# Transformer decoder layer: self-attention, cross-attention and low-rank feed-forward

A Trainium2 kernel in raw Bass, and a series of changes to it. Each change is traced through the code, then its result is given.

The kernel runs a decoder layer over B batches as a software pipeline: in each step one batch is `early` (normalise and project), one `mid` (score maxima), one `late` (scores, exponentials, attention) and one `post` (output projection, cross-attention). Every engine runs the same sequence of `between` and `heads` calls from `steps`, unrolled at both ends and looped in the middle, and the feed-forward part then runs over pairs of batches. Projected queries and keys are cut into high, middle and low parts, and the sync engine's transfers stack these per head into `qs` and `ks`, two buffers each, chosen by batch parity. The eight PSUM banks are shared between stages. All ordering comes from counting semaphores together with each engine's own program order.

## The inputs

The reference program's inputs, by name, type and shape:

~~~text
x: float32 [8, 256, 256]
ctx_1024: float32 [8, 120, 256]
mask_BxS2_bf0: bool [8, 120]
mask_BxS2_bk1: bool [8, 120]
L0_attn_Wq: float32 [256, 256]
L0_attn_bq: float32 [256]
L0_attn_Wk: float32 [256, 256]
L0_attn_bk: float32 [256]
L0_attn_Wv: float32 [256, 256]
L0_attn_bv: float32 [256]
L0_attn_Wo: float32 [256, 256]
L0_attn_bo: float32 [256]
L0_xattn_U_w: float32 [256, 256]
L0_xattn_D_param: float32 [1, 256]
L0_ffn_U1: float32 [256, 64]
L0_ffn_V1: float32 [64, 1024]
L0_ffn_b1: float32 [1024]
L0_ffn_U2: float32 [1024, 64]
L0_ffn_V2: float32 [64, 256]
L0_ffn_b2: float32 [256]
~~~

## The kernel

This version passes the check below. Parts that the changes do not touch are left out, as marked.

~~~python
from contextlib import ExitStack
import numpy as np
import concourse.bass as bass
from concourse import mybir
ALU = mybir.AluOpType
ACT = mybir.ActivationFunctionType
AX = mybir.AxisListType
F32 = mybir.dt.float32
F32R = mybir.dt.float32r
BF16 = mybir.dt.bfloat16
U8 = mybir.dt.uint8
P = 128
EPS = 1e-5
MASKED = -3.0e38
Q_PARTS = (0, 0, 0, 1, 1, 2)
K_PARTS = (0, 1, 2, 0, 1, 0)
class Batch:
    def __init__(self, b, parity, turn):
        self.b, self.parity, self.turn = b, parity, turn
def batch_at(pair, k):
    return Batch(2 * pair + k, k % 2, pair + k // 2)
def decoder_layer(nc, io):
    B, S, D = io["x"].shape
    SC = io["ctx"].shape[1]
    NT, NC = S // P, D // P
    H, DH = 16, D // 16
    HC = H // NC
    HG = 4
    NG = H // HG
    W = 32
    F = io["b1"].shape[0] * io["b1"].shape[1]
    NF = F // P
    R = io["u1"].shape[-1]
    NP = len(Q_PARTS)
    KR = NP * DH
    KM = KR + 3
    SCALE = float(DH) ** -0.5
    FT = 2 * NT
    FN = FT * P
    LOADS = {"u1": 2, "v1": 2, "attention": 3, "ffn": 5}
    assert S == 2 * P and D == 2 * P and R == 64 and H % HG == 0 and B % 2 == 0
    ctx = ExitStack()
    with ctx:
        def sb(name, shape, dt=F32):
            return ctx.enter_context(nc.sbuf_tensor(name, shape, dt))
        def sem(name):
            return ctx.enter_context(nc.semaphore(name))
# ... lines 48 to 101 left out
        bank = [ctx.enter_context(nc.psum_tensor(f"bank{i}", [P, 512], F32)) for i in range(8)]
        def chunks(t):
            return bank[t][:, :].rearrange("p (c n) -> p c n", c=2)
        w_in = {n: sem(n + "_loaded") for n in (*weights, "bq", "bk", "bv", "attention", "ffn")}
# ... lines 106 to 129 left out
        low_ps, low_h, low_ok = sem("low_in_psum"), sem("low_high"), sem("low_ready")
        hid_ps, gel_ok, gel_used, r2_ok = (sem(n) for n in ("hidden_in_psum", "gelu_ready", "gelu_used", "rank2_ready"))
        out_ps, b2_added, y_ok, stored = sem("ffn_in_psum"), sem("b2_added"), sem("y_ready"), sem("stored")
        def wait(eng, s, n):
            if not (isinstance(n, int) and n <= 0):
                eng.wait_ge(s, n)
        PAIRS = B // 2
        block = ctx.enter_context(nc.Block())
        def steps(eng, between, heads, last):
            def at(b):
                return [batch_at(0, b + d) if 0 <= b + d < B else None for d in range(4)]
            for b in range(-3, 0):
                between(*at(b))
                heads(*at(b))
            whole = (B - 3) // 2
            with eng.Fori(0, whole) as pair:
                for k in range(2):
                    now = [batch_at(pair, k + d) for d in range(4)]
                    between(*now)
                    heads(*now)
            for b in range(2 * whole, B - 1):
                between(*at(b))
                heads(*at(b))
            between(*at(B - 1))
            last(at(B - 1)[0])
        @block.sync
        def _(sp):
            sp.dma_start(xres[:, 0:1], io["x"][0:1].rearrange("b (t p) d -> p b t d", p=P)).then_inc(x_in[0], 16)
            for n in ("wq", "wk", "wv"):
                sp.dma_start(weights[n][0][:], io[n].rearrange("(c p) n -> p c n", p=P)).then_inc(w_in[n], 16)
            sp.dma_start(xres[:, 1:2], io["x"][1:2].rearrange("b (t p) d -> p b t d", p=P)).then_inc(x_in[1], 16)
            for n in ("uw", "wo"):
                sp.dma_start(weights[n][0][:], io[n].rearrange("(c p) n -> p c n", p=P)).then_inc(w_in[n], 16)
            sp.dma_start(xres[:, 2:B], io["x"][2:B].rearrange("b (t p) d -> p b t d", p=P)).then_inc(x_in[2], 16)
            for half in range(2):
                sp.dma_start(weights["u1"][0][:, :, half * R:(half + 1) * R], io["u1"].rearrange("(c p) n -> p c n", p=P)).then_inc(w_in["u1"], 16)
                sp.dma_start(weights["v1"][0][half * R:(half + 1) * R, :], io["v1"]).then_inc(w_in["v1"], 16)
                sp.dma_start(v2[half * R:(half + 1) * R, :], io["v2"]).then_inc(w_in["ffn"], 16)
            sp.dma_start(u2[:], io["u2"].rearrange("(f p) n -> p f n", p=P)).then_inc(w_in["ffn"], 16)
            sp.dma_start(b1[:], io["b1"]).then_inc(w_in["ffn"], 16)
            sp.dma_start(b2[:], io["b2"].partition_broadcast(P)).then_inc(w_in["ffn"], 16)
            cuts = (("k", 0, part_h), ("q", 0, part_h), ("q", 1, part_m), ("q", 2, part_l), ("k", 1, part_m), ("k", 2, part_l))
            stacks = {"q": (qp, Q_PARTS, qs), "k": (kp, K_PARTS, ks)}
            def stack(e, half):
                for n, level, done in cuts:
                    parts, which, dst = stacks[n]
                    if half == 0:
                        sp.wait_ge(done[n], e.b + 1)
                    for row in (i for i, w in enumerate(which) if w == level):
                        sp.dma_start(
                            dst[e.parity][row * DH:(row + 1) * DH, half * H // 2:(half + 1) * H // 2].rearrange("r (h c) s -> r h (c s)", c=NC),
                            parts[e.parity][half * P // 2:(half + 1) * P // 2, level].rearrange("p c s -> p (c s)")).then_inc(stacked[e.parity][half], 16)
            def heads(post, late, mid, early):
                if early:
                    stack(early, 0)
                if post and mid:
                    sp.wait_ge(pv_ps, post.b + 1)
                    sp.dma_start(cbuf[mid.parity][:], io["ctx"][mid.b]).then_inc(c_in[mid.parity], 16)
            def between(post, late, mid, early):
                if mid:
                    if post:
                        sp.wait_ge(sc_ps, H * (post.b + 1))
                    stack(mid, 1)
            steps(sp, between, heads, lambda post: None)
            def store(b):
                sp.wait_ge(y_ok, b + 1)
                sp.dma_start(io["out"][bass.ds(b, 1)].rearrange("b (t p) d -> p b t d", p=P), xres[:, bass.ds(b, 1)]).then_inc(stored, 16)
            with sp.Fori(0, B) as b:
                store(b)
            sp.wait_ge(stored, 16 * B)
        @block.gpsimd
        def _(pool):
            pool.memset(ident[:], 0.0).then_inc(ident_ok, 1)
            pool.memset(ident_bf[:], 0.0).then_inc(ident_ok, 1)
            pool.memset(minus_half[:], -0.5).then_inc(const_ok, 1)
            pool.memset(eps_sb[:], EPS).then_inc(const_ok, 1)
            pool.wait_ge(ident_ok, 2)
            for m in (ident, ident_bf):
                pool.affine_select(out=m[:], in_=m[:], compare_op=ALU.not_equal, fill=1.0, base=0,
                                   pattern=[[-1, P]], channel_multiplier=1).then_inc(ident_ok, 1)
            pool.wait_ge(const_ok, 2)
            pool.wait_ge(ident_ok, 4)
            def rstd_of(ln, n, tiles):
                pool.wait_ge(ln_mv[ln], n + 1)
                pool.tensor_tensor(var_eps[ln][:, 0:tiles], mv[ln][:, 0:tiles, 1], eps_sb[:, 0:tiles], ALU.add).then_inc(ln_var[ln], 1)
                pool.wait_ge(ln_var[ln], n + 1)
                pool.tensor_tensor(rstd[ln][:, 0:tiles], var_eps[ln][:, 0:tiles], minus_half[:, 0:tiles], ALU.pow).then_inc(ln_rstd[ln], 1)
            def cut(n, whole, rest, parts, e, low_part):
                if not low_part:
                    pool.wait_ge(full[n], e.b + 1)
                    pool.wait_ge(part_h[n], e.b + 1)
                    pool.tensor_tensor(rest[:], whole[:], parts[e.parity][:, 0], ALU.subtract).then_inc(rest1[n], 1)
                else:
                    pool.wait_ge(part_m[n], e.b + 1)
                    pool.tensor_tensor(parts[e.parity][:, 2], rest[:], parts[e.parity][:, 1], ALU.subtract).then_inc(part_l[n], 1)
            def heads(post, late, mid, early):
                if post:
                    rstd_of(1, post.b, NT)
                if late:
                    if isinstance(late.b, int) and late.b == 0:
                        pool.wait_ge(w_in["attention"], 16 * LOADS["attention"])
                    pool.wait_ge(ln_done[0], late.b + 1)
                    pool.tensor_tensor(xres[:, late.b], xres[:, late.b], bo[:, None, :].to_broadcast([P, NT, D]), ALU.add).then_inc(bo_added, 1)
                if early:
                    cut("q", qf, qr, qp, early, False)
                    cut("q", qf, qr, qp, early, True)
                    cut("k", kf, kr, kp, early, False)
                    cut("k", kf, kr, kp, early, True)
                if late and not mid:
                    for i in range(2):
                        rstd_of(2, i, FT)
            def between(post, late, mid, early):
                if early:
                    rstd_of(0, early.b, NT)
            def ffn(i, post, more):
                if post:
                    rstd_of(1, post.b, NT)
                elif more:
                    rstd_of(2, i + 1, FT)
                pool.wait_ge(ln_done[2], i + 1)
                pair = xres[:, bass.ds(2 * i, 2)].rearrange("p b t d -> p (b t) d")
                pool.tensor_tensor(pair, pair, b2[:, None, :].to_broadcast([P, FT, D]), ALU.add).then_inc(b2_added, 1)
            def ffn_first(post):
                pool.wait_ge(w_in["ffn"], 16 * LOADS["ffn"])
                ffn(0, post, True)
            steps(pool, between, heads, ffn_first)
            with pool.Fori(1, PAIRS - 1) as i:
                ffn(i, None, True)
            ffn(PAIRS - 1, None, False)
        @block.vector
        def _(dve):
            def fill_buffers():
                for i in range(2):
                    dve.memset(vsb[i][:], 0.0).then_inc(v_zero, 1)
                dve.memset(smax_p[:], 0.0).then_inc(v_zero, 1)
                dve.wait_ge(v_zero, 3)
                for i in range(2):
                    dve.memset(vsb[i][:, :, :, DH:DH + 1], 1.0).then_inc(v_zero, 1)
            def weight_low(n, order=tuple(weights)):
                whole, high, lo = weights[n]
                dve.wait_ge(w_high, order.index(n) + 1)
                dve.tensor_tensor(lo[:], whole[:], high[:].bitcast(F32), ALU.subtract).then_inc(w_low, 1)
            def norm_stats(ln, n, x, tiles):
                for t in range(tiles):
                    last = dve.bn_stats(stats[ln][:, t], x[:, t])
                last.then_inc(ln_stats[ln], 1)
                dve.wait_ge(ln_stats[ln], n + 1)
                dve.memset(wait_pad[:], 0.0)
                for t in range(tiles):
                    last = dve.bn_aggr(mv[ln][:, t], stats[ln][:, t])
                last.then_inc(ln_mv[ln], 1)
            def norm_apply(ln, n, x, y, tiles):
                dve.wait_ge(ln_rstd[ln], n + 1)
                for t in range(tiles):
                    last = dve.tensor_scalar(y[:, t], x[:, t], mv[ln][:, t, 0:1], rstd[ln][:, t:t + 1], ALU.subtract, ALU.mult)
                last.then_inc(ln_done[ln], 1)
            def low_part(ps, parts, high_ok, lo_ok, n):
                dve.wait_ge(high_ok, n + 1)
                dve.tensor_tensor(parts[1][:], ps, parts[0][:].bitcast(F32), ALU.subtract).then_inc(lo_ok, 1)
            def maximum(mid, h):
                dve.wait_ge(max_ps, H * mid.b + h + 1)
                dve.tensor_reduce(smax[:, :, h], chunks(h % 2), AX.X, ALU.max).then_inc(max_read, 1)
            def post_uq(p):
                dve.wait_ge(uq_ps, p.b + 1)
                for c in range(NC):
                    last = dve.tensor_scalar(uqT[:, c], bank[7][:, 256 + c * SC:256 + (c + 1) * SC], 0.0, dpar[:, c:c + 1], ALU.max, ALU.mult)
                last.then_inc(uq_ok, 1)
            def post_mask(p, scores):
                dve.wait_ge(xs_ps, p.b + 1)
                dve.tensor_scalar(neg_mask[:], mask_u8[:, p.b], MASKED, None, ALU.mult).then_inc(mask_ok, 1)
                dve.wait_ge(mask_ok, p.b + 1)
                dve.memset(wait_pad[:], 0.0)
# ... lines 302 to 307 left out
            def post_sum(p):
                dve.wait_ge(xs_exp, p.b + 1)
                dve.reciprocal(xrec[:], xsum[:]).then_inc(xs_rec, 1)
            def post_add(p, values):
                dve.wait_ge(xs_rec, p.b + 1)
                dve.wait_ge(pv_ps, p.b + 1)
# ... lines 314 to 316 left out
                last.then_inc(x2_ok, 1)
            def heads(post, late, mid, early):
                for h in range(H):
                    if mid and 1 <= h < H - 1:
                        maximum(mid, h + 1)
                    if early and isinstance(early.b, int) and early.b == 0:
                        for n in {2: ("wk", "wv"), 5: ("uw", "wo"), 7: ("u1", "v1")}.get(h, ()):
                            weight_low(n)
                        if h == 8:
                            for i in range(2):
                                dve.memset(ks[i][KR:P], 1.0).then_inc(const_ok, 1)
                    if post:
                        if h == 0:
                            norm_stats(1, post.b, x1, NT)
                        if h == 1:
                            norm_apply(1, post.b, x1, x1n, NT)
                        if h == 4:
                            low_part(chunks(6), x1T, x1T_h, x1T_l, post.b)
                        if h == 9:
                            post_mask(post, 6)
                        if h == 12:
                            post_sum(post)
                        if h == 14:
                            post_add(post, 7)
                    if late and not mid:
                        if h == 2:
                            ffn_stats(0)
                        if h == 3:
                            ffn_norm(0)
                        if h == 6:
                            ffn_turned(0, (0, 1))
                        if h == 7:
                            ffn_stats(1)
                        if h == 8:
                            ffn_norm(1)
                        if h == 14:
                            ffn_low(0)
            def between(post, late, mid, early):
                if late:
                    dve.wait_ge(max_read, H * (late.b + 1))
                    dve.tensor_scalar(smax_p[:, :, 0], smax[:], -1.0, None, ALU.mult).then_inc(msplit, 1)
                    dve.wait_ge(msplit, 3 * late.b + 1)
                    dve.scalar_tensor_tensor(out=smax_r[:], in0=smax[:], scalar=-1.0, in1=smax_p[:, :, 0], op0=ALU.mult, op1=ALU.subtract).then_inc(msplit, 1)
                    dve.wait_ge(msplit, 3 * late.b + 2)
                    dve.tensor_copy(smax_p[:, :, 1], smax_r[:]).then_inc(msplit, 1)
                    dve.wait_ge(msplit, 3 * late.b + 3)
                    dve.tensor_tensor(smax_p[:, :, 2], smax_r[:], smax_p[:, :, 1], ALU.subtract).then_inc(mparts, 1)
                if early:
                    if isinstance(early.b, int) and early.b <= 2:
                        dve.wait_ge(x_in[early.b], 16)
                    norm_stats(0, early.b, xres[:, early.b], NT)
                    if isinstance(early.b, int) and early.b == 0:
                        fill_buffers()
                if mid:
                    if isinstance(mid.b, int) and mid.b == 0:
                        dve.wait_ge(w_in["bv"], 16)
                    dve.wait_ge(qkv_ps["v"], mid.b + 1)
                    dve.tensor_tensor(vsb[mid.parity][:, :, :, 0:DH], bank[6][:, :].rearrange("p (t h w) -> p t h w", t=NT, w=DH),
                                      bv[:, None, :].to_broadcast([P, NT, D]).rearrange("p t (h w) -> p t h w", w=DH), ALU.add).then_inc(v_ok, 1)
                if post:
                    n = post.b
                    if isinstance(n, int) and n == 0:
                        dve.wait_ge(w_in["attention"], 16 * LOADS["attention"])
                    dve.wait_ge(cT_ps, n + 1)
                    dve.tensor_copy(cT[:], bank[7][:, 0:NC * SC].rearrange("p (c n) -> p c n", c=NC)).then_inc(cT_ok, 1)
                if early:
                    wait(dve, xT_ps, early.b)
                    norm_apply(0, early.b, xres[:, early.b], xn, NT)
                    if isinstance(early.b, int) and early.b == 0:
                        weight_low("wq")
                if post:
                    for t in range(NT):
                        rows = bank[2 + t][:, :].rearrange("p (h w) -> p h w", w=W)
                        dve.wait_ge(att_ps, NT * n + t + 1)
                        dve.reciprocal(att_rec[:, t], rows[:, :, DH]).then_inc(att_rc, 1)
                        dve.wait_ge(att_rc, NT * n + t + 1)
                        dve.tensor_tensor(att[:, t].rearrange("p (h w) -> p h w", w=DH), rows[:, :, 0:DH],
                                          att_rec[:, t, :, None].to_broadcast([P, H, DH]), ALU.mult).then_inc(att_ok, 1)
                    post_uq(post)
                    low_part(chunks(5), attT, attT_h, attT_l, n)
                if early:
                    low_part(chunks(6), xT, xT_h, xT_l, early.b)
                if mid:
                    for h in range(2):
                        maximum(mid, h)
                if post:
                    dve.wait_ge(proj_ps, n + 1)
                    dve.wait_ge(bo_added, n + 1)
                    dve.tensor_tensor(x1[:], xres[:, n], chunks(4), ALU.add).then_inc(x1_ok, 1)
                    dve.wait_ge(x1_ok, n + 1)
            def pair_of(i):
                return xres[:, bass.ds(2 * i, 2)].rearrange("p b t d -> p (b t) d")
            def ffn_stats(i):
                norm_stats(2, i, pair_of(i), FT)
            def ffn_norm(i):
                wait(dve, x2T_ps, NC * i)
                norm_apply(2, i, pair_of(i), x2n, FT)
            def ffn_turned(i, banks):
                for c in range(NC):
                    dve.wait_ge(x2T_h, NC * i + c + 1)
                    dve.tensor_tensor(x2T[1][:, c], bank[banks[c]][:, :], x2T[0][:, c].bitcast(F32), ALU.subtract).then_inc(x2T_l, 1)
            def ffn_low(i):
# ... lines 419 to 422 left out
                dve.tensor_tensor(low[R:P], bank[5][R:P, :], low[R:P].bitcast(F32), ALU.subtract).then_inc(low_ok, 1)
            def ffn_out(i, half):
                dve.wait_ge(out_ps, 2 * i + half + 1)
                dve.wait_ge(b2_added, i + 1)
                y = xres[:, 2 * i + half]
                dve.tensor_tensor(y, y, chunks((4, 2)[half]), ALU.add).then_inc(y_ok, 1)
            def ffn(i, post, before, more):
                if post:
                    norm_stats(1, post.b, x1, NT)
                elif more:
                    ffn_stats(i + 1)
                if before:
                    ffn_out(i - 1, 0)
                if post:
                    norm_apply(1, post.b, x1, x1n, NT)
                elif more:
                    ffn_norm(i + 1)
                if before:
                    ffn_out(i - 1, 1)
                if more:
                    ffn_turned(i + 1, (6, 7))
                if post:
                    low_part(chunks(2), x1T, x1T_h, x1T_l, post.b)
                    post_mask(post, 2)
                if more:
                    ffn_low(i + 1)
                if post:
                    post_sum(post)
                dve.wait_ge(gel_used, NF // 2 * (i + 1))
                dve.tensor_copy(rank2[:], bank[3][:, :]).then_inc(r2_ok, 1)
                if post:
                    post_add(post, 6)
                    dve.wait_ge(x2_ok, B)
# ... lines 456 to 462 left out
        def _(act):
# ... lines 464 to 471 left out
            def weight_high(n):
                act.wait_ge(w_in[n], 16 * LOADS.get(n, 1))
                act.activation(weights[n][1][:], weights[n][0][:], ACT.Copy).then_inc(w_high, 1)
            def high_part(ps, parts, ps_ok, high_ok, n):
                act.wait_ge(ps_ok, n + 1)
                act.activation(parts[0][:], ps, ACT.Copy).then_inc(high_ok, 1)
            def project_out(n, t, whole, parts, bias, e):
                act.wait_ge(qkv_ps[n], e.b + 1)
                if isinstance(e.b, int) and e.b == 0:
                    act.wait_ge(w_in["b" + n], 16)
                for c in range(NC):
                    last = act.activation(whole[:, c], chunks(t)[:, c], ACT.Identity, bias=bias[:, c:c + 1])
                last.then_inc(full[n], 1)
                for c in range(NC):
                    last = act.activation(parts[e.parity][:, 0, c], chunks(t)[:, c], ACT.Identity, bias=bias[:, c:c + 1])
                last.then_inc(part_h[n], 1)
            def middle_part(n, rest, parts, e):
                act.wait_ge(rest1[n], e.b + 1)
                act.activation(parts[e.parity][:, 1], rest[:], ACT.Copy).then_inc(part_m[n], 1)
            def softmax_head(s, h):
                g = h // HG
                if h % HG == 0 and g >= 2:
                    act.wait_ge(av_done, NG * s.b + g - 1)
                act.wait_ge(sc_ps, H * s.b + h + 1)
                act.activation(probs[g % 2][:, h % HG], chunks(2 + h % 2), ACT.Exp, scale=SCALE).then_inc(exp_done, 1)
            def copy_attention(s, half):
                act.wait_ge(av_done, NG * s.b + 2 * half + 2)
                act.activation(att_raw[:, 2 * half:2 * half + 2], chunks(4), ACT.Copy).then_inc(av_evac, 1)
            def post_exp(p):
                act.wait_ge(xs_neg, p.b + 1)
                for t in range(NT):
                    last = act.activation(xp[:, t], xsc[:, t], ACT.Exp, bias=xneg[:, t:t + 1], accum_out=xsum[:, t:t + 1])
                last.then_inc(xs_exp, 1)
            def post_up(p, t):
                act.wait_ge(up_ps, p.b + 1)
                act.activation(upT[:], chunks(t), ACT.Relu).then_inc(up_ok, 1)
            def post_xpT(p, t):
                act.wait_ge(xpT_ps, p.b + 1)
                act.activation(xpT[:], bank[t][0:SC, 0:S], ACT.Copy).then_inc(xpT_ok, 1)
            def heads(post, late, mid, early):
                for h in range(H):
                    if late:
                        softmax_head(late, h)
                        if h == 10:
                            copy_attention(late, 0)
                    if early:
                        if isinstance(early.b, int) and early.b == 0:
                            for n in {1: ("wk", "wv"), 5: ("uw", "wo"), 7: ("u1", "v1")}.get(h, ()):
                                weight_high(n)
                        if h == 2:
                            project_out("q", 5, qf, qp, bq, early)
                        if h == (7 if late else 3):
                            project_out("k", 7, kf, kp, bk, early)
                        if h == (6 if late else 4):
                            middle_part("q", qr, qp, early)
                        if h == (11 if late else 6):
                            middle_part("k", kr, kp, early)
                    if post:
                        if h == 3:
                            high_part(chunks(6), x1T, x1T_ps, x1T_h, post.b)
                        if h == 6:
                            post_up(post, 6)
                        if h == 10:
                            post_exp(post)
                        if h == 12:
                            post_xpT(post, 5)
                    if late and not mid and h == 5:
                        ffn_turned(0, (0, 1))
            def between(post, late, mid, early):
                if post:
                    copy_attention(post, 1)
                if late:
                    act.wait_ge(mT_ps, late.b + 1)
                    act.activation(smax_T[:], bank[5][0:3 * H, 0:S // 2].bitcast(BF16), ACT.Copy).then_inc(mT_ok, 1)
                    act.wait_ge(mT_ok, late.b + 1)
                    act.dma_start(qs[late.parity][KR:KM], smax_T[:]).then_inc(mstacked[late.parity], 16)
                if post:
                    high_part(chunks(5), attT, attT_ps, attT_h, post.b)
                if early:
                    if isinstance(early.b, int) and early.b == 0:
                        weight_high("wq")
                    high_part(chunks(6), xT, xT_ps, xT_h, early.b)
            def ffn_turned(i, banks):
                for c in range(NC):
                    act.wait_ge(x2T_ps, NC * i + c + 1)
                    act.activation(x2T[0][:, c], bank[banks[c]][:, :], ACT.Copy).then_inc(x2T_h, 1)
            def ffn(i, post, more):
                for f in range(NF):
                    act.wait_ge(hid_ps, NF * i + f + 1)
                    wait(act, gel_used, NF // 2 * i + (f - 4) // 2 + 1)
                    act.activation(gel[f % 4][:], bank[f % 2][:, :], ACT.Gelu_apprx_tanh, bias=b1[:, f:f + 1]).then_inc(gel_ok, 1)
                    if more and f == 3:
                        ffn_turned(i + 1, (6, 7))
                    if post and f == 3:
                        high_part(chunks(2), x1T, x1T_ps, x1T_h, post.b)
                    if post and f == 5:
                        post_up(post, 2)
                if post:
                    post_exp(post)
                    post_xpT(post, 7)
            def ffn_first(post):
                act.wait_ge(w_in["ffn"], 16 * LOADS["ffn"])
                ffn(0, post, True)
            steps(act, between, heads, ffn_first)
            with act.Fori(1, PAIRS - 1) as i:
                ffn(i, None, True)
            ffn(PAIRS - 1, None, False)
        @block.tensor
        def _(pe):
            pe.wait_ge(ident_ok, 4)
            parts_of = {n: (h, l) for n, (_, h, l) in weights.items()}
            def products(out, left, right, first=True, last=True):
                terms = ((0, 0), (0, 1), (1, 0))
                for n, (i, j) in enumerate(terms):
                    mm = pe.matmul(out, left[i], right[j], start=first and n == 0, stop=last and n == len(terms) - 1)
                return mm
            def to_channels(t, x, tiles):
                for c in range(NC):
# ... lines 590 to 592 left out
            def project_rows(t, name, x):
                w = parts_of[name]
                for m in range(NC):
                    for c in range(NC):
                        last = products(chunks(t)[:, m], [w[i][:, c, m * P:(m + 1) * P] for i in range(2)], [x[i][:, c] for i in range(2)], c == 0, c == NC - 1)
                return last
            def project_tokens(t, name, x, tiles=range(NT)):
                w = parts_of[name]
                for k in tiles:
                    for c in range(NC):
                        last = products(chunks(t)[:, k], [x[i][:, c, k * P:(k + 1) * P] for i in range(2)], [w[i][:, c] for i in range(2)], c == 0, c == NC - 1)
                return last
            def max_scores(m, h):
                if h % (H // 2) == 0:
                    pe.wait_ge(stacked[m.parity][h // (H // 2)], 2 * NP * 16 * (m.turn + 1))
                if h >= 2:
                    pe.wait_ge(max_read, H * m.b + h - 1)
                for t in range(NT):
                    last = pe.matmul(chunks(h % 2)[:, t], qs[m.parity][0:KR, h, t * P:(t + 1) * P], ks[m.parity][0:KR, h], start=True, stop=True)
                last.then_inc(max_ps, 1)
            def scores(s, h):
                if h == 0:
                    pe.wait_ge(mstacked[s.parity], 16 * (s.turn + 1))
                if h >= 2:
                    pe.wait_ge(exp_done, H * s.b + h - 1)
                for t in range(NT):
                    last = pe.matmul(chunks(2 + h % 2)[:, t], ks[s.parity][0:KM, h, t * P:(t + 1) * P], qs[s.parity][0:KM, h], start=True, stop=True)
                last.then_inc(sc_ps, 1)
            def attend(s, g, post):
                if g == 0 and post:
                    pe.wait_ge(x1_ok, post.b + 1)
                if g == 2:
                    pe.wait_ge(av_evac, 2 * s.b + 1)
                pe.wait_ge(exp_done, H * s.b + HG * (g + 1))
                for t in range(NT):
                    for j in range(HG):
                        last = pe.matmul(chunks(4)[j * W:(j + 1) * W, g % 2], vsb[s.parity][:, t, HG * g + j], probs[g % 2][:, j, t],
                                         start=t == 0, stop=t == NT - 1, tile_position=(0, j * W))
                last.then_inc(av_done, 1)
            def post_x1T(p, t):
                pe.wait_ge(ln_done[1], p.b + 1)
                to_channels(t, x1n, NT).then_inc(x1T_ps, 1)
            def post_up(p, t):
                pe.wait_ge(x1T_l, p.b + 1)
                project_rows(t, "uw", x1T).then_inc(up_ps, 1)
            def post_xs(p, b):
                pe.wait_ge(uq_ok, p.b + 1)
                pe.wait_ge(up_ok, p.b + 1)
                for t in range(NT):
                    for c in range(NC):
                        last = pe.matmul(bank[b][:, t * SC:(t + 1) * SC], upT[:, c, t * P:(t + 1) * P], uqT[:, c], start=c == 0, stop=c == NC - 1)
                last.then_inc(xs_ps, 1)
            def post_xpT(p, b):
                pe.wait_ge(xs_exp, p.b + 1)
                for t in range(NT):
                    last = pe.transpose(bank[b][0:SC, t * P:(t + 1) * P], xp[:, t], ident[:])
                last.then_inc(xpT_ps, 1)
            def post_pv(p, b):
                pe.wait_ge(xpT_ok, p.b + 1)
                for t in range(NT):
                    last = pe.matmul(chunks(b)[:, t], xpT[:, t * P:(t + 1) * P], cbuf[p.parity][:], start=True, stop=True)
                last.then_inc(pv_ps, 1)
            def heads(post, late, mid, early):
                for h in range(H):
                    if early and h == 1:
                        pe.wait_ge(xT_l, early.b + 1)
                        if isinstance(early.b, int) and early.b == 0:
                            pe.wait_ge(w_low, 1)
                        if late and not post:
                            pe.wait_ge(mT_ok, late.b + 1)
                        project_rows(5, "wq", xT).then_inc(qkv_ps["q"], 1)
                    if mid and 1 <= h < H - 1:
                        max_scores(mid, h + 1)
                    if late and 1 <= h < H - 1:
                        scores(late, h + 1)
                    if late and h % HG == 1 and h > HG:
                        attend(late, h // HG - 1, post)
                    if early and h == (6 if late else 2):
                        if isinstance(early.b, int) and early.b == 0:
                            pe.wait_ge(w_low, 2)
                        project_rows(7, "wk", xT).then_inc(qkv_ps["k"], 1)
                    if post:
                        if h == 3:
                            post_x1T(post, 6)
                        if h == 5:
                            post_up(post, 6)
                        if h == 8:
                            post_xs(post, 6)
                        if h == 12:
                            if early:
                                pe.wait_ge(part_h["q"], early.b + 1)
                            post_xpT(post, 5)
                        if h == 14:
                            if early:
                                pe.wait_ge(part_h["k"], early.b + 1)
                            post_pv(post, 7)
                    if late and not mid:
                        if h == 4:
                            ffn_turn(0, (0, 1))
                        if h == 14:
                            low_rank(0)
            def between(post, late, mid, early):
                def values(tiles):
                    return project_tokens(6, "wv", xT, tiles)
                if mid:
                    if isinstance(mid.b, int) and mid.b == 0:
                        pe.wait_ge(w_low, 3)
                    values([0])
                if post:
                    n = post.b
                    attend(post, NG - 1, None)
                if late:
                    pe.wait_ge(mparts, late.b + 1)
                    if mid:
                        pe.wait_ge(part_h["q"], mid.b + 1)
                    for t in range(NT):
                        last = pe.transpose(bank[5][0:5 * H, t * P // 2:(t + 1) * P // 2].bitcast(BF16),
                                            smax_p[:, t].rearrange("p k h -> p (k h)"), ident_bf[:])
                    last.then_inc(mT_ps, 1)
                if post:
                    pe.wait_ge(c_in[post.parity], 16 * (post.turn + 1))
                    if mid:
                        pe.wait_ge(part_h["k"], mid.b + 1)
                    if not late:
                        pe.wait_ge(x2_ok, n)
                    for c in range(NC):
                        last = pe.transpose(bank[7][:, c * SC:(c + 1) * SC], cbuf[post.parity][:, c * P:(c + 1) * P], ident[0:SC, 0:SC])
                    last.then_inc(cT_ps, 1)
                if mid:
                    values([1]).then_inc(qkv_ps["v"], 1)
                if post:
                    pe.wait_ge(av_evac, 2 * n + 2)
                    for t in range(NT):
                        for g in range(NG):
                            last = pe.transpose(bank[2 + t][:, g * P:(g + 1) * P], att_raw[:, g, t * P:(t + 1) * P], ident[:])
                        last.then_inc(att_ps, 1)
                    pe.wait_ge(cT_ok, n + 1)
                    for m in range(NC):
                        for c in range(NC):
                            last = pe.matmul(bank[7][:, 256 + m * SC:256 + (m + 1) * SC], weights["uw"][0][:, c, m * P:(m + 1) * P], cT[:, c],
                                             start=c == 0, stop=c == NC - 1)
                    last.then_inc(uq_ps, 1)
# ... lines 735 to 749 left out
                if late:
                    if isinstance(late.b, int) and late.b == 0:
                        pe.wait_ge(const_ok, 4)
                        pe.wait_ge(v_zero, 5)
                    for h in range(2):
                        scores(late, h)
                if post:
# ... lines 757 to 761 left out
                    pe.wait_ge(attT_l, n + 1)
                    project_tokens(4, "wo", attT).then_inc(proj_ps, 1)
            def ffn_turn(i, banks):
                pe.wait_ge(ln_done[2], i + 1)
# ... lines 766 to 784 left out
            def rank(i, f):
# ... lines 786 to 789 left out
                last.then_inc(gel_used, 1)
            def ffn(i, post, more):
                for f in range(0, NF, 2):
                    if post and f == 4:
                        post_xs(post, 2)
                    if f + 2 < NF:
                        hidden(i, f + 2)
                        hidden(i, f + 3)
                    rank(i, f)
                    if f == 0 and more:
                        ffn_turn(i + 1, (6, 7))
                    if f == 2:
                        if post:
                            post_x1T(post, 2)
                        if more:
                            low_rank(i + 1)
                        if post:
                            post_up(post, 2)
                if more:
                    hidden(i + 1, 0)
                    hidden(i + 1, 1)
                if post:
                    post_xpT(post, 7)
                pe.wait_ge(r2_ok, i + 1)
                for half in range(2):
                    if post and half == 1:
                        post_pv(post, 6)
                    for t in range(NT):
                        k = half * NT + t
                        last = pe.matmul(chunks((4, 2)[half])[:, t], rank2[:, k * P:(k + 1) * P], v2[:], start=True, stop=True)
                    last.then_inc(out_ps, 1)
# ... lines 821 to 824 left out
INS = ("x", "ctx", "mask", "wq", "wk", "wv", "wo", "uw", "bq", "bk", "bv", "bo", "dpar", "u1", "v1", "b1", "u2", "v2", "b2")
def kernel(x, ctx_1024, mask_BxS2_bf0, mask_BxS2_bk1, L0_attn_Wq, L0_attn_bq, L0_attn_Wk, L0_attn_bk, L0_attn_Wv, L0_attn_bv,
           L0_attn_Wo, L0_attn_bo, L0_xattn_U_w, L0_xattn_D_param, L0_ffn_U1, L0_ffn_V1, L0_ffn_b1, L0_ffn_U2, L0_ffn_V2, L0_ffn_b2):
    import concourse.bacc as bacc
    from concourse.bass_utils import run_bass_kernel_spmd
    heads, D = 16, x.shape[-1]
    chunks, dh = D // P, D // heads
    def head_minor(w):
        w = np.asarray(w)
        w4 = w.reshape(2, heads // 2 // chunks, chunks, dh, *w.shape[1:])
        return np.transpose(w4, (2, 0, 3, 1, *range(4, w4.ndim))).reshape(w.shape)
    def columns(v):
        return np.asarray(v).reshape(-1, P).T
    laid = {
        "x": x, "ctx": ctx_1024, "mask": mask_BxS2_bk1,
        "wq": head_minor(L0_attn_Wq).T, "wk": head_minor(L0_attn_Wk).T, "wv": np.asarray(L0_attn_Wv).T, "wo": np.asarray(L0_attn_Wo).T,
        "uw": np.asarray(L0_xattn_U_w).T, "bq": columns(head_minor(L0_attn_bq)), "bk": columns(head_minor(L0_attn_bk)),
        "bv": L0_attn_bv, "bo": L0_attn_bo, "dpar": columns(L0_xattn_D_param), "u1": L0_ffn_U1, "v1": L0_ffn_V1,
        "b1": columns(L0_ffn_b1), "u2": L0_ffn_U2, "v2": L0_ffn_V2, "b2": L0_ffn_b2,
    }
    nc = bacc.Bacc("TRN2", target_bir_lowering=False, num_devices=1)
    arrays, io = {}, {}
    for name in INS:
        a = np.ascontiguousarray(laid[name])
        arrays[f"in_{name}"] = a
        io[name] = nc.dram_tensor(f"in_{name}", a.shape, mybir.dt.from_np(a.dtype), kind="ExternalInput").ap()
    io["out"] = nc.dram_tensor("out_y", x.shape, F32, kind="ExternalOutput").ap()
# ... lines 852 to 854 left out
~~~

## The check

Each version is built for the chip and then run in the instruction-level simulator with its race detector on. The run must end, and the outputs must be finite and agree with the reference within bounds. A version can fail by a data race (a PSUM bank conflict among them), a semaphore race, a deadlock, NaN or inf, wrong values, a read of memory that it has not written, or a refusal by the build. The simulator fills memory that was never written with NaN and refuses most reads of bytes that still belong to an earlier tile.

## Change 1, to the kernel above

~~~diff
--- before.py
+++ after.py
@@ -133,6 +133,8 @@
         def wait(eng, s, n):
             if not (isinstance(n, int) and n <= 0):
                 eng.wait_ge(s, n)
+        def place(h):
+            return h % HC * NC + h // HC
         PAIRS = B // 2
         block = ctx.enter_context(nc.Block())
         def steps(eng, between, heads, last):
@@ -173,22 +175,23 @@
             def stack(e, half):
                 for n, level, done in cuts:
                     parts, which, dst = stacks[n]
-                    if half == 0:
+                    if half != 1:
                         sp.wait_ge(done[n], e.b + 1)
                     for row in (i for i, w in enumerate(which) if w == level):
-                        sp.dma_start(
-                            dst[e.parity][row * DH:(row + 1) * DH, half * H // 2:(half + 1) * H // 2].rearrange("r (h c) s -> r h (c s)", c=NC),
-                            parts[e.parity][half * P // 2:(half + 1) * P // 2, level].rearrange("p c s -> p (c s)")).then_inc(stacked[e.parity][half], 16)
+                        rows, part = dst[e.parity][row * DH:(row + 1) * DH], parts[e.parity][:, level]
+                        if half is None:
+                            sp.dma_start(rows.rearrange("r (h c) s -> r h (c s)", c=NC), part.rearrange("p c s -> p (c s)")).then_inc(stacked[e.parity][1], 16)
+                        else:
+                            sp.dma_start(rows.rearrange("r (h c) s -> r h c s", c=NC)[:, :, half], part[:, half]).then_inc(stacked[e.parity][half], 16)
             def heads(post, late, mid, early):
                 if early:
-                    stack(early, 0)
+                    stack(early, 0 if late else None)
                 if post and mid:
                     sp.wait_ge(pv_ps, post.b + 1)
                     sp.dma_start(cbuf[mid.parity][:], io["ctx"][mid.b]).then_inc(c_in[mid.parity], 16)
             def between(post, late, mid, early):
-                if mid:
-                    if post:
-                        sp.wait_ge(sc_ps, H * (post.b + 1))
+                if mid and post:
+                    sp.wait_ge(sc_ps, H * (post.b + 1))
                     stack(mid, 1)
             steps(sp, between, heads, lambda post: None)
             def store(b):
@@ -288,7 +291,7 @@
                 dve.tensor_tensor(parts[1][:], ps, parts[0][:].bitcast(F32), ALU.subtract).then_inc(lo_ok, 1)
             def maximum(mid, h):
                 dve.wait_ge(max_ps, H * mid.b + h + 1)
-                dve.tensor_reduce(smax[:, :, h], chunks(h % 2), AX.X, ALU.max).then_inc(max_read, 1)
+                dve.tensor_reduce(smax[:, :, place(h)], chunks(h % 2), AX.X, ALU.max).then_inc(max_read, 1)
             def post_uq(p):
                 dve.wait_ge(uq_ps, p.b + 1)
                 for c in range(NC):
@@ -603,12 +606,17 @@
                         last = products(chunks(t)[:, k], [x[i][:, c, k * P:(k + 1) * P] for i in range(2)], [w[i][:, c] for i in range(2)], c == 0, c == NC - 1)
                 return last
             def max_scores(m, h):
-                if h % (H // 2) == 0:
-                    pe.wait_ge(stacked[m.parity][h // (H // 2)], 2 * NP * 16 * (m.turn + 1))
+                if h == 0:
+                    if isinstance(m.b, int) and m.b < 2:
+                        pe.wait_ge(stacked[m.parity][1], 2 * NP * 16)
+                    else:
+                        pe.wait_ge(stacked[m.parity][0], 2 * NP * 16 * m.turn)
+                if h == HC:
+                    pe.wait_ge(stacked[m.parity][1], 2 * NP * 16 * (m.turn + 1))
                 if h >= 2:
                     pe.wait_ge(max_read, H * m.b + h - 1)
                 for t in range(NT):
-                    last = pe.matmul(chunks(h % 2)[:, t], qs[m.parity][0:KR, h, t * P:(t + 1) * P], ks[m.parity][0:KR, h], start=True, stop=True)
+                    last = pe.matmul(chunks(h % 2)[:, t], qs[m.parity][0:KR, place(h), t * P:(t + 1) * P], ks[m.parity][0:KR, place(h)], start=True, stop=True)
                 last.then_inc(max_ps, 1)
             def scores(s, h):
                 if h == 0:
@@ -616,7 +624,7 @@
                 if h >= 2:
                     pe.wait_ge(exp_done, H * s.b + h - 1)
                 for t in range(NT):
-                    last = pe.matmul(chunks(2 + h % 2)[:, t], ks[s.parity][0:KM, h, t * P:(t + 1) * P], qs[s.parity][0:KM, h], start=True, stop=True)
+                    last = pe.matmul(chunks(2 + h % 2)[:, t], ks[s.parity][0:KM, place(h), t * P:(t + 1) * P], qs[s.parity][0:KM, place(h)], start=True, stop=True)
                 last.then_inc(sc_ps, 1)
             def attend(s, g, post):
                 if g == 0 and post:
@@ -831,8 +839,8 @@
     chunks, dh = D // P, D // heads
     def head_minor(w):
         w = np.asarray(w)
-        w4 = w.reshape(2, heads // 2 // chunks, chunks, dh, *w.shape[1:])
-        return np.transpose(w4, (2, 0, 3, 1, *range(4, w4.ndim))).reshape(w.shape)
+        w4 = w.reshape(chunks, heads // chunks, dh, *w.shape[1:])
+        return np.transpose(w4, (0, 2, 1, *range(3, w4.ndim))).reshape(w.shape)
     def columns(v):
         return np.asarray(v).reshape(-1, P).T
     laid = {
~~~

The change regroups the projected heads by channel chunk, stacks the first two batches whole and later ones one chunk per step, and addresses heads by `place(h)`. Two things are to be checked: whether `head_minor`, `stack`, `smax`, `max_scores` and `scores` all put head h at one slot, and whether each `stacked` wait covers the transfers into the `qs` and `ks` slots read after it.

The new `head_minor` reshapes to `(chunks, heads // chunks, dh, ...)` and transposes by `(0, 2, 1)`, so head h lies in chunk h // 8 at partitions d * 8 + h % 8. Both branches of `stack` split the slots as `(h c)` with c = 2, so the head lands in slot 2 * (h % 8) + h // 8, which is `place(h)`. `maximum` writes that column of `smax`, the transposed rows enter `qs[late.parity][KR:KM]` in column order, and `max_scores` and `scores` index by `place(h)`. All five agree.

Each `stack` call issues 12 transfers, 192 counts. Batches 0 and 1 add 192 to `stacked[..][1]`, where their head 0 waits. Batch 2, turn 1, waits for 192 on `[0]` at head 0 and for 384 on `[1]` at head 8.

For reuse, `early` shares parity with `late`. Chunk 0 starts after `part_h["k"]`, posted at head 7 behind `softmax_head(late, 7)`, whose `sc_ps` wait covers heads 0 to 7, the even slots. Chunk 1 waits for `H * (post.b + 1)`, all 16 heads.

Verdict: it passes the check.

Result: the version passed the check.

## Change 2, to the kernel above

~~~diff
--- before.py
+++ after.py
@@ -396,9 +396,6 @@
                     low_part(chunks(5), attT, attT_h, attT_l, n)
                 if early:
                     low_part(chunks(6), xT, xT_h, xT_l, early.b)
-                if mid:
-                    for h in range(2):
-                        maximum(mid, h)
                 if post:
                     dve.wait_ge(proj_ps, n + 1)
                     dve.wait_ge(bo_added, n + 1)
@@ -429,13 +426,13 @@
             def ffn(i, post, before, more):
                 if post:
                     norm_stats(1, post.b, x1, NT)
-                elif more:
+                if more:
                     ffn_stats(i + 1)
                 if before:
                     ffn_out(i - 1, 0)
                 if post:
                     norm_apply(1, post.b, x1, x1n, NT)
-                elif more:
+                if more:
                     ffn_norm(i + 1)
                 if before:
                     ffn_out(i - 1, 1)
~~~

The change removes the `maximum` calls for heads 0 and 1 from the vector engine's `between` and turns two `elif more` branches of its `ffn` into `if more`. Two things are to be checked: whether `max_read` reaches every count waited for with all H columns of `smax` written, and whether `ffn_stats` and `ffn_norm` run once per pair, in step with `ln_stats[2]`, `ln_rstd[2]` and `ln_done[2]`.

`max_scores` for a head h of 2 or more runs `pe.wait_ge(max_read, H * m.b + h - 1)` before its matmuls, since the heads alternate between two banks. `maximum` posts one `max_read` count per call. The calls that remain are in `heads`, `if mid and 1 <= h < H - 1`, which pass `h + 1`: heads 2 to 15, 14 counts per batch, with columns 0 and 1 of `smax` unwritten.

Take batch 0 as `mid`. At head 1 the tensor engine comes to `max_scores(mid, 2)` and waits for `max_read` 1, while the count is 0. The vector engine's first call is `maximum(mid, 2)`, which waits for `max_ps` 3. Heads 0 and 1 account for two counts; the third is posted by the held `max_scores(mid, 2)`. Each engine waits for the other, and batch 1's `wk` projection at head 2 is queued behind.

The `ffn` edit is a second fault: with `i` 0 and both `post` and `more` it repeats `ffn_stats(1)` and `ffn_norm(1)`, which `heads` already runs. That lies in later steps, and the pipeline stops in its second.

Verdict: it deadlocks.

Result: the version deadlocked.

~~~text
DeadlockException: Deadlock detected!
simulate(): machine quiescent with 60 timeline(s) still parked — deadlock:
  core 0 I-100: parked on SemWait { wait: SyncWait { sync_type: semaphore, id: 146, ant_name: Some("k_part_h"), wait_mode: sem_ge_imm, wait_value: Some(2), wait_reg: None }, receive_overhead_ns: 0 }
  core 0 I-1502: parked on SemWait { wait: SyncWait { sync_type: semaphore, id: 141, ant_name: Some("k_in_psum"), wait_mode: sem_ge_imm, wait_value: Some(2), wait_reg: None }, receive_overhead_ns: 8 }
  core 0 I-1503: parked on DeviceAcquire { device: Engine { engine: Activation, component: WAIT_STAGE }, role: OTHER, parts: DeviceParts { mask: 65535, mode: 0 } }
  core 0 I-1504: parked on DeviceAcquire { device: Engine { engine: Activation, component: WAIT_STAGE }, role: OTHER, parts: DeviceParts { mask: 65535, mode: 0 } }
[cut]
~~~

## Change 3, to the kernel above

~~~diff
--- before.py
+++ after.py
@@ -516,15 +516,15 @@
                             copy_attention(late, 0)
                     if early:
                         if isinstance(early.b, int) and early.b == 0:
-                            for n in {1: ("wk", "wv"), 5: ("uw", "wo"), 7: ("u1", "v1")}.get(h, ()):
+                            for n in {1: ("wk", "wv"), 4: ("uw", "wo"), 6: ("u1", "v1")}.get(h, ()):
                                 weight_high(n)
                         if h == 2:
                             project_out("q", 5, qf, qp, bq, early)
-                        if h == (7 if late else 3):
+                        if h == 7:
                             project_out("k", 7, kf, kp, bk, early)
-                        if h == (6 if late else 4):
+                        if h == 6:
                             middle_part("q", qr, qp, early)
-                        if h == (11 if late else 6):
+                        if h == 11:
                             middle_part("k", kr, kp, early)
                     if post:
                         if h == 3:
@@ -562,9 +562,8 @@
                     act.activation(gel[f % 4][:], bank[f % 2][:, :], ACT.Gelu_apprx_tanh, bias=b1[:, f:f + 1]).then_inc(gel_ok, 1)
                     if more and f == 3:
                         ffn_turned(i + 1, (6, 7))
-                    if post and f == 3:
+                    if post and f == 5:
                         high_part(chunks(2), x1T, x1T_ps, x1T_h, post.b)
-                    if post and f == 5:
                         post_up(post, 2)
                 if post:
                     post_exp(post)
~~~

The change gives the scalar engine's `project_out("k")` and `middle_part` fixed head positions, advances two `weight_high` groups by one head, and moves the `ffn` `high_part` to `f == 5`. Two things are to be checked: whether `gelu_ready`, `x1T_h` and `up_ok` are each posted without waiting on tensor work queued behind them, and whether banks 5 and 7 stay unwritten until `project_out` has read them.

At `f == 2` the tensor engine issues `hidden(i, 4)`, `hidden(i, 5)`, `rank(i, 2)`, `post_x1T`, `low_rank` and `post_up` in that order; `post_xs` comes at `f == 4`. Gelu 5 waits for `hid_ps` NF * i + 6 and `gel_used` NF // 2 * i + 1: hidden chunk 5 and the first `rank`, both ahead of `post_x1T`. `high_part` then takes `x1T_ps`, its `x1T_h` frees the vector `low_part`, that frees the tensor `post_up`, and the scalar `post_up` posts `up_ok` for `post_xs`. No link needs work behind its waiter.

The moved projections concern batches 0 and 1, where `late` is None. The `smax_p` transposes and `post_xpT` enter bank 5 after `part_h["q"]`; the `cbuf` transposes and `post_pv` enter bank 7 after `part_h["k"]`. The next step's projections follow `pe.wait_ge(xT_l, early.b + 1)`, which needs `xT_h`, posted by an activation behind the previous step's `project_out`. The Trainium skill's PSUM page gives ScalarE a strict FIFO queue. Each `middle_part` needs `rest1`, derived from a `project_out` ahead of it.

Verdict: it passes the check.

Result: the version passed the check.

## Change 4, on top of change 1

~~~diff
--- before.py
+++ after.py
@@ -519,15 +519,15 @@
                             copy_attention(late, 0)
                     if early:
                         if isinstance(early.b, int) and early.b == 0:
-                            for n in {1: ("wk", "wv"), 5: ("uw", "wo"), 7: ("u1", "v1")}.get(h, ()):
+                            for n in {1: ("wk", "wv"), 4: ("uw", "wo"), 6: ("u1", "v1")}.get(h, ()):
                                 weight_high(n)
                         if h == 2:
                             project_out("q", 5, qf, qp, bq, early)
-                        if h == (7 if late else 3):
+                        if h == 7:
                             project_out("k", 7, kf, kp, bk, early)
-                        if h == (6 if late else 4):
+                        if h == 6:
                             middle_part("q", qr, qp, early)
-                        if h == (11 if late else 6):
+                        if h == 11:
                             middle_part("k", kr, kp, early)
                     if post:
                         if h == 3:
@@ -565,9 +565,8 @@
                     act.activation(gel[f % 4][:], bank[f % 2][:, :], ACT.Gelu_apprx_tanh, bias=b1[:, f:f + 1]).then_inc(gel_ok, 1)
                     if more and f == 3:
                         ffn_turned(i + 1, (6, 7))
-                    if post and f == 3:
+                    if post and f == 5:
                         high_part(chunks(2), x1T, x1T_ps, x1T_h, post.b)
-                    if post and f == 5:
                         post_up(post, 2)
                 if post:
                     post_exp(post)
@@ -582,6 +581,8 @@
         @block.tensor
         def _(pe):
             pe.wait_ge(ident_ok, 4)
+            pe.wait_ge(const_ok, 4)
+            pe.wait_ge(v_zero, 5)
             parts_of = {n: (h, l) for n, (_, h, l) in weights.items()}
             def products(out, left, right, first=True, last=True):
                 terms = ((0, 0), (0, 1), (1, 0))
~~~

The change reschedules the scalar engine's projection, weight and `ffn` `high_part` steps and adds waits on `const_ok` and `v_zero` at the tensor engine's start. Two things are to be checked: whether `x1T_h` and `up_ok` are posted without needing tensor work queued behind their consumers, and whether `const_ok` reaches 4 and `v_zero` reaches 5 without needing any tensor-engine result.

Gelu 5 needs hidden chunk 5 and the first `rank`; the tensor engine issues both before `post_x1T(post, 2)`. `high_part` at `f == 5` then posts `x1T_h`, the vector `low_part` frees the tensor `post_up`, and the scalar `post_up` posts `up_ok` for `post_xs` at `f == 4`. That chain needs nothing behind its consumers.

`fill_buffers` posts `v_zero` three times and then twice, 5 in all, inside the vector engine's `between` for batch 0, after `norm_stats` on data from `x_in[0]`. No tensor result is involved.

`const_ok` gets two counts from GPSIMD, for `minus_half` and `eps_sb`. The other two are on `dve.memset(ks[i][KR:P], 1.0)` at `h == 8` of `heads`. Before `heads`, the vector engine must pass `low_part(chunks(6), xT, xT_h, xT_l, early.b)` in `between`, which waits for `xT_h` 1. The scalar engine posts that in `high_part(chunks(6), xT, xT_ps, xT_h, early.b)`, after `xT_ps` 1, the transposed input in bank 6. That transpose is tensor-engine work, all queued behind `pe.wait_ge(const_ok, 4)`, where the count stays at 2. The circle is closed at batch 0.

Verdict: it deadlocks.

Result: the version deadlocked.

~~~text
DeadlockException: Deadlock detected!
simulate(): machine quiescent with 20 timeline(s) still parked — deadlock:
  core 0 I-1457: parked on SemWait { wait: SyncWait { sync_type: semaphore, id: 137, ant_name: Some("xT_in_psum"), wait_mode: sem_ge_imm, wait_value: Some(1), wait_reg: None }, receive_overhead_ns: 8 }
  core 0 I-1459: parked on DeviceAcquire { device: Engine { engine: Activation, component: WAIT_STAGE }, role: OTHER, parts: DeviceParts { mask: 65535, mode: 0 } }
  core 0 I-1461: parked on DeviceAcquire { device: Engine { engine: Activation, component: WAIT_STAGE }, role: OTHER, parts: DeviceParts { mask: 65535, mode: 0 } }
  core 0 I-1463: parked on DeviceAcquire { device: Engine { engine: Activation, component: WAIT_STAGE }, role: OTHER, parts: DeviceParts { mask: 65535, mode: 0 } }
[cut]
~~~
